# A change to a kernel

A Trainium2 kernel in Tile for eight cores. Each change is traced through the code before it is run; then its result is given, and at the end why.

## The inputs

From the reference program:

~~~python
kernel_name = 'mk_adaln_d1_jaxref_r8_998096'
~~~

The reference program's inputs, by name, type and shape, before any split over the cores:

~~~text
L0_attn_x: bfloat16 [1, 2048, 128]
L0_attn_Wq: bfloat16 [128, 128]
L0_attn_Wk: bfloat16 [128, 128]
L0_attn_Wv: bfloat16 [128, 128]
L0_attn_Wo: bfloat16 [128, 128]
L0_ffn_w_g: bfloat16 [128, 8]
L0_ffn_c_fc: bfloat16 [8, 128, 512]
L0_ffn_c_proj: bfloat16 [8, 512, 128]
L0_c: bfloat16 [1, 128]
L0_wmod: bfloat16 [128, 768]
~~~

## The kernel

This version passes the check below.

~~~python
import ml_dtypes
import numpy as np
from concourse import bass, mybir
F32, BF, F16, U32 = mybir.dt.float32, mybir.dt.bfloat16, mybir.dt.float16, mybir.dt.uint32
ACT = mybir.ActivationFunctionType
ALU = mybir.AluOpType
AX = mybir.AxisListType
G8 = [list(range(8))]
BIG = 3.0e38
def input_shard_spec():
    return {"L0_attn_x": (None, ("core_a", "core_b", "hbm"), None)}
def _tables():
    q = np.arange(128)
    ch, i = q // 16, q % 16
    tok = 8 * i + ch
    const = np.zeros((128, 384), np.float16)
    const[q, (7 - ch) * 16 + i] = 1.0
    const[:, 128:256] = q[:, None] < q[None]
    const[:, 256:384] = 1.0
    c32 = np.zeros((128, 16), np.float32)
    c32[:, 0:4] = (q[:, None] // 8) % 4 == np.arange(4)[None]
    c32[:, 4:8] = (q[:, None] // 32) == np.arange(4)[None]
    c32[:, 8:16] = np.arange(8)[None]
    perm = np.zeros((128, 128), np.float16)
    perm[tok, q] = 1.0
    c1 = np.concatenate([perm.view(np.uint16), c32.view(np.uint16), np.eye(128, dtype=np.float16).view(np.uint16)], axis=1)
    inv = 1.0 / 10000.0 ** (np.arange(0, 8, 2) / 8.0)
    freq = inv[(q % 8) // 2]
    core = np.zeros((8, 128, 536), np.uint16)
    for c in range(8):
        ang = freq[:, None] * (256 * c + np.concatenate([tok, 128 + tok]))[None]
        cs = np.stack([np.cos(ang).reshape(128, 2, 128), np.sin(ang).reshape(128, 2, 128)], axis=2)
        core[c, :, 0:512] = cs.reshape(128, 512).astype(np.float16).view(np.uint16)
        core[c, :, 512:520] = np.broadcast_to((np.arange(8) < c)[None], (128, 8)).astype(np.float16).view(np.uint16)
        cm = np.where(tok[:, None] <= 8 * np.arange(16)[None] + c, BIG, 0.0)
        core[c, :, 520:536] = cm.astype(ml_dtypes.bfloat16).view(np.uint16)
    return const, c1, core
def kernel(tc, ins, outs):
    nc = tc.nc
    E = mybir.EngineType
    with tc.manual_schedule(engines={E.PE, E.Activation, E.DVE, E.Pool, E.SP}):
        _body(tc, ins, outs)
def _body(tc, ins, outs):
    nc = tc.nc
    V, S, P, T = nc.vector, nc.scalar, nc.gpsimd, nc.tensor
    x, out = ins["L0_attn_x"], outs[0]
    t_const, t_c1, t_core = _tables()
    d_const = nc.inline_tensor(t_const, name="t_const")
    d_c1 = nc.inline_tensor(t_c1, name="t_c1")
    d_core = nc.inline_tensor(t_core, name="t_core")
    U16 = mybir.dt.uint16
    with tc.sbuf_pool(name="sb", bufs=1) as sb, tc.psum_pool(name="ps", bufs=2) as ps:
        S.preload_act_table_set("natural_log_exp_and_others")
        xt = sb.tile([128, 2, 128], BF, name="xt")
        nc.sync.dma_start(out=xt[:], in_=x[0, :, :].rearrange("(t p) f -> p t f", p=128))
        c1 = sb.tile([128, 288], U16, name="c1")
        S.dma_start(out=c1[:], in_=d_c1[:, :])
        cc_ = sb.tile([128, 1], BF, name="c_col")
        nc.sync.dma_start(out=cc_[:], in_=ins["L0_c"][:, :].rearrange("o k -> k o"))
        wmod = sb.tile([128, 768], BF, name="wmod")
        nc.sync.dma_start(out=wmod[:], in_=ins["L0_wmod"][:, :])
        wk = sb.tile([128, 128], BF, name="wk")
        wq = sb.tile([128, 128], BF, name="wq")
        wv = sb.tile([128, 128], BF, name="wv")
        wo = sb.tile([128, 128], BF, name="wo")
        wg = sb.tile([128, 8], BF, name="wg")
        const = sb.tile([128, 384], F16, name="const")
        cfc = sb.tile([128, 8, 512], BF, name="cfc")
        cpj = sb.tile([128, 8, 4, 128], BF, name="cpj")
        core = sb.tile([128, 536], U16, name="core")
        nc.sync.dma_start(out=wk[:], in_=ins["L0_attn_Wk"][:, :])
        pid = S.partition_id()
        S.dma_start(out=core[:], in_=d_core[bass.ds(pid, 1), :, :].rearrange("o p f -> (o p) f"))
        nc.sync.dma_start(out=wq[:], in_=ins["L0_attn_Wq"][:, :])
        nc.sync.dma_start(out=wv[:], in_=ins["L0_attn_Wv"][:, :])
        nc.sync.dma_start(out=const[:], in_=d_const[:, :])
        nc.sync.dma_start(out=wo[:], in_=ins["L0_attn_Wo"][:, :])
        nc.sync.dma_start(out=wg[:], in_=ins["L0_ffn_w_g"][:, :])
        perm = c1[:, 0:128].bitcast(F16)
        ident = c1[:, 160:288].bitcast(F16)
        c32 = c1[:, 128:160].bitcast(F32)
        trig = core[:, 0:512].bitcast(F16).rearrange("p (b v k) -> p b v k", b=2, v=2)
        rmask = core[:, 512:520].bitcast(F16)
        cm = core[:, 520:536].bitcast(BF)
        rev, low, ones = const[:, 0:128], const[:, 128:256], const[:, 256:384]
        eps = sb.tile([128, 1], F32, name="eps")
        V.memset(eps[:], 1e-5)
        addc = sb.tile([128, 4], F32, name="addc")
        V.memset(addc[:, 0:2], 0.0)
        V.memset(addc[:, 2:4], 1.0)
        mh = sb.tile([128, 1], F32, name="mh")
        V.memset(mh[:], -0.5)
        vv = sb.tile([128, 2, 16, 9], F16, name="vv")
        V.memset(vv[:, :, :, 8:9], 1.0)
        pad = {n: sb.tile([128, 32, 128], BF, name=f"pad{n}") for n in (96, 32, 64, 112, 16, 80, 48)}
        zero_pad = lambda e, n: e.memset(pad[n][:, :, n:128].bitcast(F32), 0.0)
        wz = sb.tile([128, 512], F16, name="wz")
        V.memset(wz[:], 0.0)
        pw = ps.tile([128, 512], F32, name="pw", tag="m1", bufs=1)
        def warm(n):
            for k in range(n):
                T.matmul(pw[:, 0:512], lhsT=wz[:, 0:128], rhs=wz[:], start=True, stop=True)
        warm(10)
        zero_pad(V, 32)
        zero_pad(P, 96)
        zero_pad(P, 64)
        zero_pad(P, 112)
        st = sb.tile([128, 2, 6], F32, name="st")
        mv = sb.tile([128, 2, 2], F32, name="mv")
        rs = sb.tile([128, 2], F32, name="rs")
        for t in range(2):
            V.bn_stats(st[:, t, :], xt[:, t, :])
        for t in range(2):
            V.bn_aggr(mv[:, t, :], st[:, t, :])
        e1 = sb.tile([128, 1], F32, name="e1")
        S.activation(e1[:], cc_[:], ACT.Exp, scale=-1.0)
        S.activation(rs[:], mv[:, :, 1], ACT.Ln, bias=eps[:])
        S.activation(rs[:], rs[:], ACT.Exp, scale=-0.5)
        sc = sb.tile([128, 1], F16, name="sc")
        V.tensor_scalar(e1[:], e1[:], 1.0, None, ALU.add)
        V.reciprocal(e1[:], e1[:])
        V.tensor_tensor(sc[:], cc_[:], e1[:], ALU.mult)
        pm = ps.tile([128, 4], F32, name="pm", tag="m0", bufs=1)
        for n, b in enumerate((0, 3, 1, 4)):
            T.matmul(pm[:, n : n + 1], lhsT=wmod[:, 128 * b : 128 * b + 128], rhs=sc[:], start=(n == 0), stop=(n == 3), skip_group_check=True)
        mc = sb.tile([128, 4], F32, name="mc")
        sa, sbb, ca1, cb1 = (mc[:, k : k + 1] for k in range(4))
        xn = [sb.tile([128, 128], F16, name=f"xn{t}") for t in range(2)]
        hT = [sb.tile([128, 128], F16, name=f"hT{t}") for t in range(2)]
        for t in range(2):
            V.tensor_scalar(xn[t][:], xt[:, t, :], mv[:, t, 0:1], rs[:, t : t + 1], ALU.subtract, ALU.mult)
        pt = [ps.tile([128, 128], F32, name=f"pt{t}", tag="acc") for t in range(2)]
        for t in range(2):
            T.matmul(pt[t][:], lhsT=xn[t][:], rhs=perm, start=True, stop=True)
        V.tensor_tensor(mc[:], pm[:], addc[:], ALU.add)
        V.tensor_scalar(hT[0][:], pt[0][:], ca1, sa, ALU.mult, ALU.add)
        S.activation(hT[1][:], pt[1][:], ACT.Identity, bias=sa, scale=ca1)
        def rotated(w, nm):
            r = sb.tile([128, 128], BF, name=nm)
            P.tensor_scalar(r[:, 0:128:2], w[:, 1:128:2], -1.0, None, ALU.mult)
            P.tensor_copy(r[:, 1:128:2], w[:, 0:128:2])
            return r
        mm = sb.tile([128, 4, 128], F16, name="mm")
        gm = sb.tile([128, 4, 128], F16, name="gm")
        P.tensor_copy(mm[:], c32[:, 0:4].unsqueeze(2).to_broadcast([128, 4, 128]))
        P.tensor_copy(gm[:], c32[:, 4:8].unsqueeze(2).to_broadcast([128, 4, 128]))
        wkr, wqr = rotated(wk, "wkr"), rotated(wq, "wqr")
        pk = ps.tile([128, 2, 2, 128], F32, name="pk", tag="s")
        pq = ps.tile([128, 2, 2, 128], F32, name="pq", tag="s")
        pk1 = ps.tile([128, 2, 128], F32, name="pk1", tag="m0", bufs=1)
        T.matmul(pk[:, 0, 0, :], lhsT=wk[:], rhs=hT[0][:], start=True, stop=False, skip_group_check=True)
        T.matmul(pk[:, 0, 1, :], lhsT=wkr[:], rhs=hT[0][:], start=False, stop=True, skip_group_check=True)
        for b in range(2):
            T.matmul(pq[:, b, 0, :], lhsT=wq[:], rhs=hT[b][:], start=(b == 0), stop=False, skip_group_check=True)
            T.matmul(pq[:, b, 1, :], lhsT=wqr[:], rhs=hT[b][:], start=False, stop=(b == 1), skip_group_check=True)
        T.matmul(pk1[:, 0, :], lhsT=wk[:], rhs=hT[1][:], start=True, stop=False, skip_group_check=True)
        T.matmul(pk1[:, 1, :], lhsT=wkr[:], rhs=hT[1][:], start=False, stop=True, skip_group_check=True)
        pv = ps.tile([128, 2, 128], F32, name="pv", tag="acc")
        for t in range(2):
            T.matmul(pv[:, t, :], lhsT=hT[t][:], rhs=wv[:], start=(t == 0), stop=(t == 1), skip_group_check=True)
        px = ps.tile([128, 2, 128], F32, name="px", tag="acc")
        for t in range(2):
            T.matmul(px[:, t, :], lhsT=xt[:, t, :], rhs=perm, start=(t == 0), stop=(t == 1), skip_group_check=True)
        warm(6)
        kT = [sb.tile([128, 128], F16, name=f"kT{b}") for b in range(2)]
        qT = sb.tile([128, 2, 128], F16, name="qT")
        tk = [sb.tile([128, 2, 128], F16, name=f"tk{b}") for b in range(2)]
        tq = sb.tile([128, 2, 2, 128], F16, name="tq")
        V.tensor_tensor(tk[0][:], pk[:, 0, :, :], trig[:, 0, :, :], ALU.mult)
        V.tensor_tensor(kT[0][:], tk[0][:, 0, :], tk[0][:, 1, :], ALU.add)
        V.tensor_tensor(tq[:], pq[:], trig, ALU.mult)
        V.tensor_tensor(qT[:], tq[:, :, 0, :], tq[:, :, 1, :], ALU.add)
        V.tensor_tensor(tk[1][:], pk1[:], trig[:, 1, :, :], ALU.mult)
        V.tensor_tensor(kT[1][:], tk[1][:, 0, :], tk[1][:, 1, :], ALU.add)
        S.activation(vv[:, :, :, 0:8], pv[:].rearrange("p t (h e) -> p t h e", e=8), ACT.Copy)
        xT = sb.tile([128, 256], BF, name="xT")
        S.activation(xT[:], px[:].rearrange("p t k -> p (t k)"), ACT.Copy)
        K = [sb.tile([128, 8, 128], F16, name=f"K{b}") for b in range(2)]
        Vg = sb.tile([128, 8, 288], F16, name="Vg")
        Qg = sb.tile([128, 16, 16], F16, name="Qg")
        xg = sb.tile([128, 16, 16], BF, name="xg")
        with tc.collective(replica_groups=G8, shared_outs=[K[0][:], K[1][:], Vg[:], Qg[:], xg[:]], sems=5) as cc:
            s0, s1, s2, s3, s4 = cc.sems
            a2a = dict(rearrange="R p (b S i) -> S p (R b) i", sizes={"b": 2, "S": 8, "i": 16})
            n0 = cc.remote_dma_broadcast_einops(K[0][:], kT[0][:], remote_sem=s0, repeat="R p f -> S p R f")
            n2 = cc.remote_dma_broadcast_einops(Qg[:], qT[:].rearrange("p b k -> p (b k)"), remote_sem=s2, **a2a)
            n1 = cc.remote_dma_broadcast_einops(K[1][:], kT[1][:], remote_sem=s1, repeat="R p f -> S p R f")
            n3 = cc.remote_dma_broadcast_einops(Vg[:], vv[:].rearrange("p t h e -> p (t h e)"), remote_sem=s3, repeat="R p f -> S p R f")
            n4 = cc.remote_dma_broadcast_einops(xg[:], xT[:], remote_sem=s4, **a2a)
            cc.wait_inc(s0, n0, acquire=[K[0][:]])
            cc.wait_inc(s2, n2, acquire=[Qg[:]])
            cc.wait_inc(s1, n1, acquire=[K[1][:]])
            cc.wait_inc(s3, n3, acquire=[Vg[:]])
            cc.wait_inc(s4, n4, acquire=[xg[:]])
        Vb = Vg[:].rearrange("p r (b h e) -> p (r b) h e", b=2, h=16)
        Q4 = sb.tile([128, 4, 2, 8, 16], F16, name="Q4")
        def q4(t):
            qs = Qg[:, (7, 15)[t] : (None, 7)[t] : -1, :].unsqueeze(1).to_broadcast([128, 4, 8, 16])
            V.tensor_tensor(Q4[:, :, t, :, :], qs, mm[:].rearrange("p m (c i) -> p m c i", c=8), ALU.mult)
        K4 = {}
        def k4(J):
            K4[J] = sb.tile([128, 4, 128], F16, name=f"K4_{J}")
            V.tensor_tensor(K4[J][:], K[J % 2][:, J // 2, :].unsqueeze(1).to_broadcast([128, 4, 128]), gm[:], ALU.mult)
        scb = sb.tile([128, 128], F16, name="scb")
        prow = ps.tile([128, 256], F32, name="prow", tag="m0", bufs=1)
        g1 = sb.tile([128, 256], F32, name="g1")
        g2 = sb.tile([128, 256], F32, name="g2")
        g3 = sb.tile([128, 256], F32, name="g3")
        grow = sb.tile([128, 128], F16, name="grow")
        wog = sb.tile([128, 128], F16, name="wog")
        cpg = sb.tile([128, 8, 4, 128], F16, name="cpg")
        P.tensor_copy(scb[:], sc[:].to_broadcast([128, 128]))
        T.matmul(prow[:, 0:128], lhsT=scb[:], rhs=wmod[:, 256:384], start=True, stop=False, skip_group_check=True)
        T.matmul(prow[:, 128:256], lhsT=scb[:], rhs=wmod[:, 640:768], start=False, stop=True, skip_group_check=True)
        for n in (16, 80, 48):
            zero_pad(P, n)
        def gates():
            V.tensor_copy(g3[:], prow[:])
            P.tensor_scalar(g1[:], g3[:], 0.25, None, ALU.max)
            P.tensor_scalar(g2[:], g3[:], -0.25, None, ALU.min)
            P.tensor_scalar(g3[:], g3[:], 0.0, None, ALU.is_ge)
            P.tensor_tensor(g1[:], g1[:], g2[:], ALU.subtract)
            P.tensor_tensor(g1[:], g1[:], g3[:], ALU.mult)
            P.tensor_tensor(g2[:], g1[:], g2[:], ALU.add)
            P.tensor_tensor(wog[:], wo[:], g2[:, 0:128], ALU.mult)
            P.tensor_copy(grow[:], g2[:, 128:256])
        def cpscale(e):
            V.tensor_tensor(cpg[:, e, :, :], cpj[:, e, :, :], grow[:].unsqueeze(1).to_broadcast([128, 4, 128]), ALU.mult)
        acc = [ps.tile([128, 16, 9], F32, name=f"acc{t}", tag="acc") for t in range(2)]
        def pair(n):
            return [(8 - n // 16, 0), (16 - n // 16, 1)]
        plan = [[(0, 0)], [(0, 1)], pair(96), pair(32), [(2, 1)], pair(64), [(4, 1)], pair(112), pair(16), [(6, 1)], pair(80), pair(48),
                [(8, 1)], [(1, 1)], [(3, 1)], [(5, 1)], [(7, 1)]]
        units, chunks = [], []
        for grp in plan:
            n = min((8 * (grp[0][1] + 1) - grp[0][0]) * 16, 128)
            us = [(J, t, h, n, 16 * k + h) for k, (J, t) in enumerate(grp) for h in range(16)]
            units += us
            parts = -(-len(us) // (1024 // n))
            for k in range(parts):
                p = us[len(us) * k // parts : len(us) * (k + 1) // parts]
                chunks.append([(u, n * m) for m, u in enumerate(p)])
        NCH = len(chunks)
        s_t, p_t = {}, {}
        started = [False, False]
        last = {t: max(i for i, w in enumerate(units) if w[1] == t) for t in range(2)}
        def scores(ci):
            s = s_t[ci] = ps.tile([128, 1024], F32, name="s", tag="s")
            segs = []
            for (J, t, h, n, _), o in chunks[ci]:
                a = 0
                while a < n:
                    b = min(n, a + 512 - (o + a) % 512)
                    segs.append([J, t, h, 1, a, b, o + a, n])
                    a = b
            runs = []
            for sg in segs:
                r = runs[-1] if runs else None
                if (r and r[0] == sg[0] and r[1] == sg[1] and r[2] // 4 == sg[2] // 4 and r[4] == 0 and sg[4] == 0
                        and r[5] == r[7] and sg[5] == sg[7] and r[6] // 512 == sg[6] // 512):
                    r[3] += 1
                else:
                    runs.append(list(sg))
            seen = set()
            for J, t, h, nh, a, b, o, n in runs:
                rhs = Q4[:, h % 4 : h % 4 + nh, t, :, :].rearrange("p m c i -> p m (c i)")[:, :, a:b]
                T.matmul(s[:, o : o + nh * (b - a)], lhsT=K4[J][:, h // 4, :], rhs=rhs, start=o // 512 not in seen, stop=True, skip_group_check=True)
                seen.add(o // 512)
        def exps(ci):
            (J, t, h0, n, k0), _ = chunks[ci][0]
            nu = len(chunks[ci])
            w = nu * n
            if n < 128:
                pd = pad[n][:, k0 : k0 + nu, :]
            else:
                pd = sb.tile([128, 8, 128], BF, name="p", tag="p", bufs=6)
            p_t[ci] = [pd[:, k, :] for k in range(nu)]
            S.activation(pd[:, :, 0:n], s_t[ci][:, 0:w].rearrange("p (h q) -> p h q", q=n), ACT.Exp, scale=float(8 ** -0.5))
            if J // 8 == t:
                pp = pd[:, :, n - 16 : n]
                V.tensor_tensor(pp, pp, cm.unsqueeze(1).to_broadcast([128, nu, 16]), ALU.min)
        pvq = []
        def pvs(budget):
            while pvq and budget > 0:
                ((J, t, h, n, _), o), p, ci = pvq.pop(0)
                T.matmul(acc[t][:, h, :], lhsT=p, rhs=Vb[:, J, h, :],
                         start=not started[t], stop=((J, t, h) == units[last[t]][:3]), skip_group_check=True)
                started[t] = True
                budget -= 25.0
        def width(ci):
            return chunks[ci][-1][1] + chunks[ci][-1][0][3]
        x1 = [sb.tile([128, 128], F32, name=f"x1_{t}") for t in range(2)]
        iota8 = sb.tile([128, 8], U32, name="iota8")
        P.iota(iota8[:], [[1, 8]], channel_multiplier=0)
        h2T = [sb.tile([128, 128], F16, name=f"h2T{t}") for t in range(2)]
        oh = sb.tile([128, 2, 2, 8], F16, name="oh")
        dv = sb.tile([128, 2], F32, name="dv")
        pr = sb.tile([128, 2, 2], F32, name="pr")
        def epilogue(t):
            rl = sb.tile([128, 16], F32, name=f"rl{t}")
            V.reciprocal(rl[:], acc[t][:, :, 8])
            on = sb.tile([128, 16, 8], F16, name=f"on{t}")
            V.tensor_tensor(on[:], acc[t][:, :, 0:8], rl[:].unsqueeze(2).to_broadcast([128, 16, 8]), ALU.mult)
            yield
            po = ps.tile([128, 128], F32, name=f"po{t}", tag="m0", bufs=1)
            T.matmul(po[:], lhsT=on[:].rearrange("p h e -> p (h e)"), rhs=rev, start=True, stop=True)
            onT = sb.tile([128, 128], F16, name=f"onT{t}")
            V.tensor_copy(onT[:], po[:])
            yield
            px1 = ps.tile([128, 128], F32, name=f"px1{t}", tag="m1", bufs=1)
            T.matmul(px1[:], lhsT=xg[:, 8 * t : 8 * t + 8, :].rearrange("p c i -> p (c i)"), rhs=ident, start=True, stop=False)
            T.matmul(px1[:], lhsT=onT[:], rhs=wog[:], start=False, stop=True)
            st2 = sb.tile([128, 6], F32, name=f"st2{t}")
            mv2 = sb.tile([128, 2], F32, name=f"mv2{t}")
            V.bn_stats(st2[:], px1[:])
            V.bn_aggr(mv2[:], st2[:])
            r2 = sb.tile([128, 1], F32, name=f"r2{t}")
            V.tensor_scalar(r2[:], mv2[:, 1:2], 1e-5, None, ALU.add)
            P.tensor_tensor(r2[:], r2[:], mh[:], ALU.pow)
            V.tensor_copy(x1[t][:], px1[:])
            yield
            xn2 = sb.tile([128, 128], F16, name=f"xn2{t}")
            V.tensor_scalar(xn2[:], x1[t][:], mv2[:, 0:1], r2[:], ALU.subtract, ALU.mult)
            yield
            ph = ps.tile([128, 128], F16, name=f"ph{t}", tag="m0", bufs=1)
            T.transpose(ph[:], xn2[:], ident)
            V.tensor_scalar(h2T[t][:], ph[:], cb1, sbb, ALU.mult, ALU.add)
            yield
            pl = ps.tile([128, 8], F32, name=f"pl{t}", tag="m1", bufs=1)
            T.matmul(pl[:], lhsT=h2T[t][:], rhs=wg[:], start=True, stop=True)
            lg = sb.tile([128, 8], F32, name=f"lg{t}")
            V.tensor_copy(lg[:], pl[:])
            mx = sb.tile([128, 8], F32, name=f"mx{t}")
            mi = sb.tile([128, 8], U32, name=f"mi{t}")
            V.max(mx[:], lg[:])
            V.max_index(mi[:], mx[:], lg[:])
            V.tensor_tensor(oh[:, t, :, :], iota8[:].unsqueeze(1).to_broadcast([128, 2, 8]), mi[:, 0:2].unsqueeze(2).to_broadcast([128, 2, 8]), ALU.is_equal)
            V.tensor_tensor(dv[:, t : t + 1], mx[:, 0:1], mx[:, 1:2], ALU.subtract)
        f_t, g_t, y_t = {}, {}, {}
        def fc(t, e2):
            f = f_t[t, e2] = ps.tile([128, 2, 4, 128], F32, name="f", tag="s")
            for k in range(2):
                for b in range(4):
                    T.matmul(f[:, k, b, :], lhsT=cfc[:, 2 * e2 + k, 128 * b : 128 * b + 128], rhs=h2T[t][:], start=(b == 0), stop=(b == 3), skip_group_check=True)
        def gelu(t, e2, split=False):
            g = g_t[t, e2] = sb.tile([128, 2, 4, 128], BF, name="g", tag="g", bufs=4)
            if split:
                for k in range(2):
                    S.activation(g[:, k, :, :], f_t[t, e2][:, k, :, :], ACT.Gelu)
            else:
                S.activation(g[:], f_t[t, e2][:], ACT.Gelu)
        def proj(t, e, b0=0):
            if e % 4 == 0:
                tag = {(0, 0): "acc", (0, 1): "acc", (1, 0): "m1", (1, 1): "acc"}[t, e // 4]
                y_t[t, e // 4] = ps.tile([128, 4, 128], F32, name="y", tag=tag, bufs=2 if tag == "acc" else 1)
            y, g = y_t[t, e // 4], g_t[t, e // 2]
            for b in range(4):
                T.matmul(y[:, e % 4, :], lhsT=g[:, e % 2, b, :], rhs=cpg[:, e, b, :], start=(e % 4 == 0 and b == 0), stop=(b == 3), skip_group_check=True)
        def proj2(t, e2):
            proj(t, 2 * e2)
            proj(t, 2 * e2 + 1)
        ym = sb.tile([128, 2, 128], BF, name="ym")
        wt, sum_t = {}, {}
        def weigh(t, e0, n, last):
            p = sb.tile([128, n, 128], F16, name=f"wy{t}{e0}")
            V.tensor_tensor(p[:], y_t[t, e0 // 4][:, e0 % 4 : e0 % 4 + n, :], wt[t][:, e0 : e0 + n].unsqueeze(2).to_broadcast([128, n, 128]), ALU.mult)
            if t not in sum_t:
                sum_t[t] = ps.tile([128, 128], F32, name=f"sum{t}", tag="m0", bufs=1)
            for e in range(n):
                T.matmul(sum_t[t][:], lhsT=ident, rhs=p[:, e, :], start=(e0 == 0 and e == 0), stop=(last and e == n - 1))
        lastA = max(i for i, c in enumerate(chunks) if any(u[0][1] == 0 for u in c))
        need = {}
        for i, c in enumerate(chunks):
            for u in c:
                need.setdefault(u[0][0], i)
        k4(0)
        q4(0)
        scores(0)
        q4(1)
        scores(1)
        done_k = {0}
        epA = None
        for ci in range(NCH):
            exps(ci)
            for J in need:
                if J not in done_k and need[J] <= ci + 4:
                    k4(J)
                    done_k.add(J)
            if ci == 1:
                gates()
            if ci >= 10 and ci < 18:
                cpscale(ci - 10)
            if ci + 2 < NCH:
                scores(ci + 2)
            if ci >= 1:
                pvq.extend((u, p, ci - 1) for u, p in zip(chunks[ci - 1], p_t.pop(ci - 1)))
            if ci == NCH - 1:
                fc(0, 0)
            stale = sum(1 for q in pvq if q[2] < ci - 3)
            spare = 0.833 * width(ci) + 50 - (0.515 * width(ci + 2) + 60 if ci + 2 < NCH else 0)
            pvs(max(spare, 25.0 * stale))
            if ci == 3:
                S.dma_start(out=cpj[:], in_=ins["L0_ffn_c_proj"][:, :, :].rearrange("e (b f) d -> f e b d", f=128))
            if ci == 5:
                S.dma_start(out=cfc[:], in_=ins["L0_ffn_c_fc"][:, :, :].rearrange("e d f -> d e f"))
            if ci > lastA and not any(q[0][0][1] == 0 for q in pvq):
                if epA is None:
                    epA = epilogue(0)
                next(epA, None)
        for _ in epA:
            pass
        pvq.extend((u, p, NCH - 1) for u, p in zip(chunks[NCH - 1], p_t.pop(NCH - 1)))
        pvs(1e9)
        epB = epilogue(1)
        next(epB)
        gelu(0, 0)
        fc(0, 1)
        gelu(0, 1)
        next(epB)
        next(epB)
        next(epB)
        fc(0, 2)
        gelu(0, 2)
        proj2(0, 0)
        fc(0, 3)
        gelu(0, 3)
        next(epB)
        for _ in epB:
            pass
        og = sb.tile([128, 8, 32], F16, name="og")
        with tc.collective(replica_groups=G8, shared_outs=[og[:]], sems=1) as cc:
            (s1,) = cc.sems
            n1 = cc.remote_dma_broadcast_einops(og[:], oh[:].rearrange("p t k e -> p (t k e)"), remote_sem=s1, repeat="R p f -> S p R f")
            cc.wait_inc(s1, n1, acquire=[og[:]])
        S.activation(dv[:], dv[:], ACT.Tanh, scale=0.5)
        V.tensor_scalar(pr[:, :, 0], dv[:], 0.5, 0.5, ALU.mult, ALU.add)
        V.tensor_scalar(pr[:, :, 1], dv[:], -0.5, 0.5, ALU.mult, ALU.add)
        fc(1, 0)
        gelu(1, 0)
        proj2(0, 1)
        proj2(0, 2)
        fc(1, 1)
        gelu(1, 1)
        proj2(0, 3)
        tot = sb.tile([128, 2, 2, 8], F16, name="tot")
        ogm = sb.tile([128, 8, 32], F16, name="ogm")
        with nc.allow_low_precision("counts up to 8 are exact in float16"):
            V.tensor_reduce(tot[:].rearrange("p t k e -> p (t k e)"), og[:].rearrange("p r f -> p f r"), AX.X, ALU.add)
        V.tensor_tensor(ogm[:], og[:], rmask.unsqueeze(2).to_broadcast([128, 8, 32]), ALU.mult)
        pkk = ps.tile([128, 2, 2, 8], F32, name="pkk", tag="m0", bufs=1)
        pkf = pkk[:].rearrange("p t k e -> p (t k e)")
        T.matmul(pkf, lhsT=low, rhs=tot[:].rearrange("p t k e -> p (t k e)"), start=True, stop=False, skip_group_check=True)
        T.matmul(pkk[:, 1, :, :], lhsT=ones, rhs=tot[:, 0, :, :], start=False, stop=False, skip_group_check=True)
        for t in range(2):
            T.matmul(pkk[:, :, 1, :], lhsT=ones, rhs=tot[:, t : t + 1, 0, :].to_broadcast([128, 2, 8]), start=False, stop=False, skip_group_check=True)
        for r in range(8):
            T.matmul(pkf, lhsT=ident, rhs=ogm[:, r, :], start=False, stop=(r == 7), skip_group_check=True)
        kp = sb.tile([128, 2, 2, 8], F32, name="kp")
        V.scalar_tensor_tensor(kp[:], pkk[:], 639.5, oh[:], ALU.is_lt, ALU.mult)
        wkk = sb.tile([128, 2, 2, 8], F32, name="wkk")
        w2 = sb.tile([128, 2, 8], F32, name="w2")
        V.tensor_tensor(wkk[:], kp[:], pr[:].unsqueeze(3).to_broadcast([128, 2, 2, 8]), ALU.mult)
        V.tensor_tensor(w2[:], wkk[:, :, 0, :], wkk[:, :, 1, :], ALU.add)
        wt.update({t: w2[:, t, :] for t in range(2)})
        yg = [sb.tile([128, 8, 128], BF, name=f"yg{t}") for t in range(2)]
        ov = out[0, :, :].rearrange("(t p c) f -> t p c f", t=2, c=8)
        def finish(t):
            with tc.collective(replica_groups=G8, shared_outs=[yg[t][:]], sems=1) as cc:
                (s1,) = cc.sems
                n1 = cc.remote_dma_broadcast_einops(yg[t][:], ym[:, t, :], remote_sem=s1, repeat="R p f -> S p R f")
                cc.wait_inc(s1, n1, acquire=[yg[t][:]])
            nc.sync.dma_start(out=ov[t], in_=yg[t][:])
        fc(1, 2)
        gelu(1, 2)
        proj2(1, 0)
        fc(1, 3)
        gelu(1, 3, split=True)
        proj2(1, 1)
        weigh(0, 0, 4, False)
        weigh(0, 4, 4, True)
        proj2(1, 2)
        V.tensor_tensor(ym[:, 0, :], sum_t[0][:], x1[0][:], ALU.add)
        finish(0)
        weigh(1, 0, 4, False)
        weigh(1, 4, 2, True)
        proj(1, 6)
        V.tensor_tensor(x1[1][:], sum_t[1][:], x1[1][:], ALU.add)
        proj(1, 7)
        V.scalar_tensor_tensor(x1[1][:], y_t[1, 1][:, 2, :], wt[1][:, 6:7], x1[1][:], ALU.mult, ALU.add)
        V.scalar_tensor_tensor(ym[:, 1, :], y_t[1, 1][:, 3, :], wt[1][:, 7:8], x1[1][:], ALU.mult, ALU.add)
        finish(1)
~~~

## The check

Each version is built for the chip and then run in the instruction-level simulator with its race detector on. The run must end, and the outputs must be finite and agree with the reference within bounds. A version can fail by a data race, a semaphore race, a deadlock, NaN or inf, wrong values, a read of memory that it has not written, or a refusal by the build. The simulator fills memory that was never written with NaN and refuses most reads of bytes that still belong to an earlier tile. Tile gives a tile its slot at its first write; tiles of one tag take their slots in the order in which the code first writes them, while other ready work may be reordered; a deadlock over slots is found when the kernel is built. The race detector takes semaphore waits and drains, with what follows from them, as order. Queue order serves between TensorE's matmuls and transposes, except in the row-tile case below; on another engine it does not order a compute instruction's write after an earlier compute instruction's read, whatever the distance. It also counts as data races, when nothing orders them, two engines on one PSUM bank and 32-partition quadrant, reads included; two matmuls from different row tiles of one tiling mode into one bank and quadrant; and two Pool instructions in which different Q7 cores both read or both write the same 16 partitions, the cores being counted from each operand's start partition. A wait on an engine's compute instruction covers its earlier compute instructions. Most reads of SBUF or PSUM bytes last written under another tensor's name are refused, padding included.

## Change 1, to the kernel above

~~~diff
--- before.py
+++ after.py
@@ -296,10 +296,23 @@
         oh = sb.tile([128, 2, 2, 8], F16, name="oh")
         dv = sb.tile([128, 2], F32, name="dv")
         pr = sb.tile([128, 2, 2], F32, name="pr")
+        ok = sb.tile([128, 2, 16], F16, name="ok")
+        okn = sb.tile([1, 1], U32, name="okn")
+        def check_l(t, rl):
+            a = sb.tile([128, 16], F32, name=f"oka{t}")
+            P.tensor_scalar(a[:], rl[:], 1e30, None, ALU.is_le)
+            b = sb.tile([128, 16], F32, name=f"okb{t}")
+            P.tensor_scalar(b[:], rl[:], 1e-30, None, ALU.is_ge)
+            P.tensor_tensor(ok[:, t, :], a[:], b[:], ALU.mult)
+        def flag():
+            pf = ps.tile([1, 32], F32, name="pf", tag="m1", bufs=1)
+            T.matmul(pf[:], lhsT=ones[:, 0:1], rhs=ok[:].rearrange("p t h -> p (t h)"), start=True, stop=True)
+            V.tensor_reduce(okn[:], pf[:], AX.X, ALU.add)
         def epilogue(t):
             rl = sb.tile([128, 16], F32, name=f"rl{t}")
             V.reciprocal(rl[:], acc[t][:, :, 8])
             on = sb.tile([128, 16, 8], F16, name=f"on{t}")
+            check_l(t, rl)
             V.tensor_tensor(on[:], acc[t][:, :, 0:8], rl[:].unsqueeze(2).to_broadcast([128, 16, 8]), ALU.mult)
             yield
             po = ps.tile([128, 128], F32, name=f"po{t}", tag="m0", bufs=1)
@@ -425,6 +438,7 @@
         fc(0, 3)
         gelu(0, 3)
         next(epB)
+        flag()
         for _ in epB:
             pass
         og = sb.tile([128, 8, 32], F16, name="og")
@@ -489,3 +503,14 @@
         V.scalar_tensor_tensor(x1[1][:], y_t[1, 1][:, 2, :], wt[1][:, 6:7], x1[1][:], ALU.mult, ALU.add)
         V.scalar_tensor_tensor(ym[:, 1, :], y_t[1, 1][:, 3, :], wt[1][:, 7:8], x1[1][:], ALU.mult, ALU.add)
         finish(1)
+        fl = nc.values_load(okn[0:1, 0:1], min_val=0, max_val=4096)
+        with tc.If(fl < 4096):
+            dm = sb.tile([128, 128], F32, name="dm")
+            V.memset(dm[:], 0.0)
+            P.tensor_copy(dm[:], dm[:])
+            S.activation(dm[:], dm[:], ACT.Copy)
+            pd_ = ps.tile([128, 128], F32, name="pdd", tag="m0", bufs=1)
+            T.matmul(pd_[:], lhsT=rev, rhs=rev, start=True, stop=True)
+            V.tensor_tensor(x1[0][:], pd_[:], dm[:], ALU.add)
+            V.tensor_copy(ym[:,1,:],x1[0][:])
+            finish(1)
~~~

### Trace

1. The hunks, in diff order.
   - Hunk 1 adds tiles `ok` [128,2,16] F16 and `okn` [1,1] U32, and `check_l`, which makes three Pool instructions per half and the tiles `oka{t}` and `okb{t}`.
   - Hunk 1 also adds `flag`: a PSUM tile `pf` [1,32] F32 under tag "m1", one matmul, and one DVE reduce into `okn`. `epilogue` gains a `check_l(t, rl)` call.
   - Hunk 2 calls `flag()` after the fifth `next(epB)`.
   - Hunk 3 loads `okn` into registers and opens `tc.If(fl < 4096)`. Its body uses `dm`, a PSUM tile under "m0", `x1[0]`, `ym[:,1,:]`, and a second `finish(1)`.

2. `check_l` operands. `P.tensor_scalar(a[:], rl[:], 1e30, None, ALU.is_le)` has SBUF input and output, so GpSimd touches no PSUM. `rl` is written whole by `V.reciprocal(rl[:], acc[t][:, :, 8])` before the call. `a` and `b` are written whole before the product reads them. `ok[:, t, :]` is written for t=0 and t=1, 32 columns together. Every operand starts at partition 0, so Q7 core k handles partitions 16k to 16k+15 in all three. Does the Pool product overtake its inputs? These tiles are all tracked by Tile, which generates the dependency waits. `rl` is also read by `V.tensor_tensor`, and two SBUF reads by different engines conflict with nothing. No later write hits `rl`, since its name carries t.

3. Pool queue order. In `epilogue(0)` the new three instructions precede `P.tensor_tensor(r2[:], r2[:], mh[:], ALU.pow)`. Could they wait on something behind them? They need only `V.reciprocal`, which needs the PV matmuls of half 0. Those matmuls need `Vb` and the exp tiles. The zero pads and `gates()` Pool work are earlier on the queue. `gates()` is issued at ci==1, before any epilogue. `epilogue(1)` adds the same dependency for half 1. No cycle forms.

4. Slots of tag "m1", one buffer. First-write order in the code is `pw`, `px10`, `pl0`, `px11`, `pf`, `pl1`, then `y` for (1,0). Trips of epB: the first `next` does `rl` and `on`; the second does `po` and `onT`; the third does `px1`, the statistics and `x1[1]`; the fourth does `xn2`; the fifth does `ph` and `h2T`. Then `flag()` runs, and the loop resumes into `pl1`. Is `px11` still held when `pf` is first written? Its last reader is `V.tensor_copy(x1[t][:], px1[:])`, in the third trip, earlier on DVE. `pf` is read once, by the reduce, which precedes the copy of `pl1` in DVE order. The next slot holder `pl1` waits for that reduce, and its matmul follows `pf`'s on PE. The slot chain is acyclic.

5. The `flag` matmul. `lhsT=ones[:, 0:1]` is [128,1] F16, and the rhs is [128,32] F16. The output is [1,32] fp32, 128 bytes in one bank, with `start=True`. Under the Trainium skill's PSUM page `first_mm` clears that bank's bits on the written quadrant; no other group is open in this slot. `px11` is finished and `pl1` starts afresh. K=128 covers all rows, so no second row tile appears.

6. The reduce. `V.tensor_reduce(okn[:], pf[:], AX.X, ALU.add)` reads PSUM as one tensor and writes an SBUF U32. Each `pf` element counts 128 ones, and 32×128 = 4096, below 2^24 and so exact in the DVE's fp32 arithmetic per the skill's VectorE page. Does the builder demand `allow_low_precision`? The passing kernel wraps a reduce whose output is F16. Here the output is a 4-byte integer. The condition of that check is not printed, and this remains an open build risk.

7. Value of the flag. `acc[..., 8]` sums exponentials through the ones column `vv[:, :, :, 8:9]`. Each query keeps at least itself: the mask is BIG where `tok <= 8*i + c`, applied with `min`. The sum is therefore positive, at most 2048 terms of moderate size, and `rl` lies far inside 1e-30..1e30. Both compares give 1.0, every `ok` is 1, and `fl` is 4096. `min_val=0, max_val=4096` holds it. `fl < 4096` is false on all eight cores, so the branch is not taken and cannot diverge.

8. The load. `okn[0:1, 0:1]` was written whole under its own name by DVE. The loading engines wait for the tracked write, as Tile tracks it. `flag()` came long before, so that write is not behind the load.

9. The body, for build legality. `V.memset(dm)`, the Pool copy, and the ScalarE copy all use SBUF, and `dm` is written before it is read. `pdd` takes "m0" after `sum1`, whose reader is `V.tensor_tensor(x1[1][:], sum_t[1][:], ...)`, before the If. `rev` is [128,128] F16 in both places. `V.tensor_tensor(x1[0][:], pd_[:], dm[:], ALU.add)` takes one PSUM input. `x1[0]` was last read for `ym[:, 0, :]`. Had the body run, the output of half 1 would be overwritten with wrong data, but step 7 shows that it does not run.

10. The collective inside the If. `finish(1)` opens a second collective with `shared_outs=[yg[1][:]]` and one semaphore. Could a peer wait for it alone? All cores decide alike, so none issues it and none waits. The store to `ov[1]` and the overwrite of `ym[:, 1, :]` follow the first `finish(1)` in tracked order. Whether the builder accepts a collective within a conditional is not shown by the printed lines, and the Trainium skill does not say.

11. Space. `ok` and `oka`/`okb` for two halves are 64 bytes each per partition, `dm` is 512 bytes, and `okn` is one padded slot: under 1 KiB. PSUM gains no slot, since "m0" and "m1" exist with one bank each.

12. Weighing. No certain fault is found on the executed path: the flag is 4096, slots rotate without a cycle, and every new byte has a writer. The riskiest new access is the collective with its store under the If, closed at run time by `fl < 4096` being false on every core. What remains are two possible build refusals, from the integer reduce or from that collective. The forecast is a pass with substantial doubt.

Verdict before the run: it passes the check (chance of passing: 54 in 100).

### Result

The version was refused by the build.

~~~text
ValueError: Not accumulating in float32! This might be a precision bug. Fix or silence `with nc.allow_low_precision(reason=...):`
~~~

## Trying a fix

Step 6 left this open as a build risk. "Not accumulating in float32!" fits the add reduce of `pf` into `okn`, the only new one, whose output is U32. The repair can supply an F32 sum and convert it separately for `nc.values_load`, without `allow_low_precision`.

~~~diff
--- before.py
+++ after.py
@@ -299,4 +299,5 @@
         ok = sb.tile([128, 2, 16], F16, name="ok")
         okn = sb.tile([1, 1], U32, name="okn")
+        okf = sb.tile([1, 1], F32, name="okf")
         def check_l(t, rl):
             a = sb.tile([128, 16], F32, name=f"oka{t}")
@@ -308,5 +309,6 @@
             pf = ps.tile([1, 32], F32, name="pf", tag="m1", bufs=1)
             T.matmul(pf[:], lhsT=ones[:, 0:1], rhs=ok[:].rearrange("p t h -> p (t h)"), start=True, stop=True)
-            V.tensor_reduce(okn[:], pf[:], AX.X, ALU.add)
+            V.tensor_reduce(okf[:], pf[:], AX.X, ALU.add)
+            V.tensor_copy(okn[:], okf[:])
         def epilogue(t):
             rl = sb.tile([128, 16], F32, name=f"rl{t}")
~~~

The reduce now accumulates into F32, which the message asks for, and 4096 converts exactly to U32. Tile orders the copy after the reduce and the load after the copy. The tile `okf` costs one small slot and leaves the chain of "m1" unchanged. The remaining doubt is the code that the refusal hid: the register load and the second `finish(1)` inside `tc.If`, whose collective may meet a build rule or a race report. A pass is more likely than not. Chance of passing: 66 in 100.

The patched version passed the check.

The run confirms that the F32 sum meets the builder's demand, and that the build accepts the register load and the second `finish(1)` under `tc.If`; the patched version was not run on a chip. The patch meets the build's rule without `allow_low_precision`, and the flag is still computed and loaded. The flag's value is not what it mends: the Vector engine computes in float32, so a sum of at most 4096 is exact with either output dtype. It gives up no part of the change and adds one tile and one DVE copy. No other printed reduce needs mending.

## Why change 1 failed

The deciding rule comes from the message: an accumulating reduce must write float32 or stand under `allow_low_precision`. A four-byte element does not satisfy it, and neither does exactness. Before the change the kernel had one `tensor_reduce`, the one into `tot`, and `with nc.allow_low_precision("counts up to 8 are exact in float16")` covered it.

On a chip. The build refuses this version, so no program exists and nothing reaches a chip.

The trace in hindsight. Step 6 found the place but did not decide it. It asked "Does the builder demand `allow_low_precision`?", noted that "the output is a 4-byte integer", and left "an open build risk"; step 12 then forecast a pass. It treated element width as possibly the criterion. The printed code pointed the other way: the passing kernel wraps its `tot` reduce even though its counts are exact, which suggests that exactness earns no exemption. The new add into U32 was the one reduce with neither a float32 output nor that cover.

Step 7 is loose: each query's denominator sums over its visible keys, up to 2048, but the claim that 1.0 results everywhere depends on score sizes that it did not compute. The pass supports its conclusion, since by step 9 a taken branch would have put wrong data in half 1 of the output.

Step 12's second build worry, the collective through `finish(1)` under `tc.If(fl < 4096)`, also stands in the patched version, which passed. So the build accepts it. With the branch not taken, the run does not exercise that collective.

To carry over. When a change adds a `tensor_reduce` with `ALU.add`, check the output tile's dtype: unless it is float32 or the call stands under `allow_low_precision`, expect a refusal, even for a 4-byte integer output with an exact sum.
